# First-tile start-up: one shared prologue schedule interleaving weight splits, piece fills, row splits and turns on ACT, DVE and PE, with later weight batches moved

A Trainium2 kernel in raw Bass, reviewed for correctness before it was run.

## The reference

~~~python
import numpy as np
import jax
import jax.numpy as jnp
def _softmax(x, axis=-1):
    return jax.nn.softmax(x, axis=axis)
def _gelu(x):
    return jax.nn.gelu(x, approximate=True)
def _silu(x):
    return jax.nn.silu(x)
def _sigmoid(x):
    return jax.nn.sigmoid(x)
def _layernorm(x, axis=-1, eps=1e-05):
    m = jnp.mean(x, axis=axis, keepdims=True)
    v = jnp.var(x, axis=axis, keepdims=True)
    return (x - m) / jnp.sqrt(v + eps)
def _scatter_add(tgt, idx, src, axis=0):
    return tgt.at[idx].add(src)
def _segment_sum(src, seg, n):
    return jax.ops.segment_sum(src, seg, n)
kernel_name = 'mk_dlrm_tower_d1_rec_r8_f53d0b'
def setup_inputs(seed: int=0):
    np.random.seed(seed)
    _w = jnp.asarray
    def _rec_inputs():
        import jax
        import jax.numpy as jnp
        _tk = jax.random.key(seed)
        dense_ctx = jax.random.normal(jax.random.fold_in(_tk, 190), (2048, 16), jnp.float32)
        ids = jnp.stack([jax.random.randint(jax.random.fold_in(_tk, 200 + f), (2048,), 0, v, jnp.int32) for f, v in enumerate([12500, 1000, 12500, 12500, 1250, 1250, 12500, 1250, 12500, 1000, 12500, 125000, 125000, 125000, 1000, 1250, 1250, 1250, 1250, 1000, 125000, 125000, 12500, 125000, 1000, 12500, 1000, 1250, 12500, 1000, 12500, 1000, 1000, 12500, 12500, 1000, 1250, 12500, 1250, 1000])], axis=1)
        tbl_0 = 0.05 * jax.random.normal(jax.random.fold_in(_tk, 500 + 0), (12500, 32), jnp.float32)
        tbl_1 = 0.05 * jax.random.normal(jax.random.fold_in(_tk, 500 + 1), (1000, 32), jnp.float32)
        tbl_2 = 0.05 * jax.random.normal(jax.random.fold_in(_tk, 500 + 2), (12500, 32), jnp.float32)
        tbl_3 = 0.05 * jax.random.normal(jax.random.fold_in(_tk, 500 + 3), (12500, 32), jnp.float32)
        tbl_4 = 0.05 * jax.random.normal(jax.random.fold_in(_tk, 500 + 4), (1250, 32), jnp.float32)
        tbl_5 = 0.05 * jax.random.normal(jax.random.fold_in(_tk, 500 + 5), (1250, 32), jnp.float32)
        tbl_6 = 0.05 * jax.random.normal(jax.random.fold_in(_tk, 500 + 6), (12500, 32), jnp.float32)
        tbl_7 = 0.05 * jax.random.normal(jax.random.fold_in(_tk, 500 + 7), (1250, 32), jnp.float32)
        tbl_8 = 0.05 * jax.random.normal(jax.random.fold_in(_tk, 500 + 8), (12500, 32), jnp.float32)
        tbl_9 = 0.05 * jax.random.normal(jax.random.fold_in(_tk, 500 + 9), (1000, 32), jnp.float32)
        tbl_10 = 0.05 * jax.random.normal(jax.random.fold_in(_tk, 500 + 10), (12500, 32), jnp.float32)
        tbl_11 = 0.05 * jax.random.normal(jax.random.fold_in(_tk, 500 + 11), (125000, 32), jnp.float32)
        tbl_12 = 0.05 * jax.random.normal(jax.random.fold_in(_tk, 500 + 12), (125000, 32), jnp.float32)
        tbl_13 = 0.05 * jax.random.normal(jax.random.fold_in(_tk, 500 + 13), (125000, 32), jnp.float32)
        tbl_14 = 0.05 * jax.random.normal(jax.random.fold_in(_tk, 500 + 14), (1000, 32), jnp.float32)
        tbl_15 = 0.05 * jax.random.normal(jax.random.fold_in(_tk, 500 + 15), (1250, 32), jnp.float32)
        tbl_16 = 0.05 * jax.random.normal(jax.random.fold_in(_tk, 500 + 16), (1250, 32), jnp.float32)
        tbl_17 = 0.05 * jax.random.normal(jax.random.fold_in(_tk, 500 + 17), (1250, 32), jnp.float32)
        tbl_18 = 0.05 * jax.random.normal(jax.random.fold_in(_tk, 500 + 18), (1250, 32), jnp.float32)
        tbl_19 = 0.05 * jax.random.normal(jax.random.fold_in(_tk, 500 + 19), (1000, 32), jnp.float32)
        tbl_20 = 0.05 * jax.random.normal(jax.random.fold_in(_tk, 500 + 20), (125000, 32), jnp.float32)
        tbl_21 = 0.05 * jax.random.normal(jax.random.fold_in(_tk, 500 + 21), (125000, 32), jnp.float32)
        tbl_22 = 0.05 * jax.random.normal(jax.random.fold_in(_tk, 500 + 22), (12500, 32), jnp.float32)
        tbl_23 = 0.05 * jax.random.normal(jax.random.fold_in(_tk, 500 + 23), (125000, 32), jnp.float32)
        tbl_24 = 0.05 * jax.random.normal(jax.random.fold_in(_tk, 500 + 24), (1000, 32), jnp.float32)
        tbl_25 = 0.05 * jax.random.normal(jax.random.fold_in(_tk, 500 + 25), (12500, 32), jnp.float32)
        tbl_26 = 0.05 * jax.random.normal(jax.random.fold_in(_tk, 500 + 26), (1000, 32), jnp.float32)
        tbl_27 = 0.05 * jax.random.normal(jax.random.fold_in(_tk, 500 + 27), (1250, 32), jnp.float32)
        tbl_28 = 0.05 * jax.random.normal(jax.random.fold_in(_tk, 500 + 28), (12500, 32), jnp.float32)
        tbl_29 = 0.05 * jax.random.normal(jax.random.fold_in(_tk, 500 + 29), (1000, 32), jnp.float32)
        tbl_30 = 0.05 * jax.random.normal(jax.random.fold_in(_tk, 500 + 30), (12500, 32), jnp.float32)
        tbl_31 = 0.05 * jax.random.normal(jax.random.fold_in(_tk, 500 + 31), (1000, 32), jnp.float32)
        tbl_32 = 0.05 * jax.random.normal(jax.random.fold_in(_tk, 500 + 32), (1000, 32), jnp.float32)
        tbl_33 = 0.05 * jax.random.normal(jax.random.fold_in(_tk, 500 + 33), (12500, 32), jnp.float32)
        tbl_34 = 0.05 * jax.random.normal(jax.random.fold_in(_tk, 500 + 34), (12500, 32), jnp.float32)
        tbl_35 = 0.05 * jax.random.normal(jax.random.fold_in(_tk, 500 + 35), (1000, 32), jnp.float32)
        tbl_36 = 0.05 * jax.random.normal(jax.random.fold_in(_tk, 500 + 36), (1250, 32), jnp.float32)
        tbl_37 = 0.05 * jax.random.normal(jax.random.fold_in(_tk, 500 + 37), (12500, 32), jnp.float32)
        tbl_38 = 0.05 * jax.random.normal(jax.random.fold_in(_tk, 500 + 38), (1250, 32), jnp.float32)
        tbl_39 = 0.05 * jax.random.normal(jax.random.fold_in(_tk, 500 + 39), (1000, 32), jnp.float32)
        _rk = jax.random.fold_in(_tk, 7)
        W_top1 = 0.0354441 * jax.random.normal(jax.random.fold_in(_tk, 801), (796, 512), jnp.float32)
        W_top2 = 0.0441942 * jax.random.normal(jax.random.fold_in(_tk, 802), (512, 256), jnp.float32)
        W_top3 = 0.0625 * jax.random.normal(jax.random.fold_in(_tk, 803), (256, 1), jnp.float32)
        b_top1 = jnp.zeros((512,), jnp.float32)
        b_top2 = jnp.zeros((256,), jnp.float32)
        return (dense_ctx, ids, tbl_0, tbl_1, tbl_2, tbl_3, tbl_4, tbl_5, tbl_6, tbl_7, tbl_8, tbl_9, tbl_10, tbl_11, tbl_12, tbl_13, tbl_14, tbl_15, tbl_16, tbl_17, tbl_18, tbl_19, tbl_20, tbl_21, tbl_22, tbl_23, tbl_24, tbl_25, tbl_26, tbl_27, tbl_28, tbl_29, tbl_30, tbl_31, tbl_32, tbl_33, tbl_34, tbl_35, tbl_36, tbl_37, tbl_38, tbl_39, W_top1, b_top1, W_top2, b_top2, W_top3)
    dense_ctx, ids, tbl_0, tbl_1, tbl_2, tbl_3, tbl_4, tbl_5, tbl_6, tbl_7, tbl_8, tbl_9, tbl_10, tbl_11, tbl_12, tbl_13, tbl_14, tbl_15, tbl_16, tbl_17, tbl_18, tbl_19, tbl_20, tbl_21, tbl_22, tbl_23, tbl_24, tbl_25, tbl_26, tbl_27, tbl_28, tbl_29, tbl_30, tbl_31, tbl_32, tbl_33, tbl_34, tbl_35, tbl_36, tbl_37, tbl_38, tbl_39, W_top1, b_top1, W_top2, b_top2, W_top3 = _rec_inputs()
    def _L0_rec_setup():
        import jax, jax.numpy as jnp
        import numpy as np
        NUM_FIELDS = 40
        _I_IDX, _J_IDX = np.triu_indices(NUM_FIELDS, k=1)
        key = jax.random.key(seed)
        k1, k2 = jax.random.split(key)
        batch, num_fields, embed_dim = (1024, NUM_FIELDS, 32)
        num_interactions = num_fields * (num_fields - 1) // 2
        embeddings = jax.random.normal(k1, (batch, num_fields, embed_dim), dtype=jnp.float32)
        W = jax.random.normal(k2, (num_interactions, embed_dim, embed_dim), dtype=jnp.float32)
        return {'embeddings': embeddings, 'W': W}
    _L0_rec_all = _L0_rec_setup()
    _L0_rec_in = {k: v for k, v in _L0_rec_all.items() if k in ('W',)}
    del _L0_rec_all
    return {'dense_ctx': dense_ctx, 'ids': ids, 'tbl_0': tbl_0, 'tbl_1': tbl_1, 'tbl_2': tbl_2, 'tbl_3': tbl_3, 'tbl_4': tbl_4, 'tbl_5': tbl_5, 'tbl_6': tbl_6, 'tbl_7': tbl_7, 'tbl_8': tbl_8, 'tbl_9': tbl_9, 'tbl_10': tbl_10, 'tbl_11': tbl_11, 'tbl_12': tbl_12, 'tbl_13': tbl_13, 'tbl_14': tbl_14, 'tbl_15': tbl_15, 'tbl_16': tbl_16, 'tbl_17': tbl_17, 'tbl_18': tbl_18, 'tbl_19': tbl_19, 'tbl_20': tbl_20, 'tbl_21': tbl_21, 'tbl_22': tbl_22, 'tbl_23': tbl_23, 'tbl_24': tbl_24, 'tbl_25': tbl_25, 'tbl_26': tbl_26, 'tbl_27': tbl_27, 'tbl_28': tbl_28, 'tbl_29': tbl_29, 'tbl_30': tbl_30, 'tbl_31': tbl_31, 'tbl_32': tbl_32, 'tbl_33': tbl_33, 'tbl_34': tbl_34, 'tbl_35': tbl_35, 'tbl_36': tbl_36, 'tbl_37': tbl_37, 'tbl_38': tbl_38, 'tbl_39': tbl_39, 'W_top1': W_top1, 'b_top1': b_top1, 'W_top2': W_top2, 'b_top2': b_top2, 'W_top3': W_top3, 'L0_rec_W': _L0_rec_in['W']}
def reference(dense_ctx, ids, tbl_0, tbl_1, tbl_2, tbl_3, tbl_4, tbl_5, tbl_6, tbl_7, tbl_8, tbl_9, tbl_10, tbl_11, tbl_12, tbl_13, tbl_14, tbl_15, tbl_16, tbl_17, tbl_18, tbl_19, tbl_20, tbl_21, tbl_22, tbl_23, tbl_24, tbl_25, tbl_26, tbl_27, tbl_28, tbl_29, tbl_30, tbl_31, tbl_32, tbl_33, tbl_34, tbl_35, tbl_36, tbl_37, tbl_38, tbl_39, W_top1, b_top1, W_top2, b_top2, W_top3, L0_rec_W):
    import jax
    import jax.numpy as jnp
    def _L0_rec_ref(embeddings, W):
        import jax, jax.numpy as jnp
        import numpy as np
        NUM_FIELDS = 40
        _I_IDX, _J_IDX = np.triu_indices(NUM_FIELDS, k=1)
        vi = embeddings[:, _I_IDX, :]
        vj = embeddings[:, _J_IDX, :]
        return jnp.einsum('bke,kef,bkf->bk', vi, W, vj)
    e = jnp.stack([tbl_0[ids[:, 0]], tbl_1[ids[:, 1]], tbl_2[ids[:, 2]], tbl_3[ids[:, 3]], tbl_4[ids[:, 4]], tbl_5[ids[:, 5]], tbl_6[ids[:, 6]], tbl_7[ids[:, 7]], tbl_8[ids[:, 8]], tbl_9[ids[:, 9]], tbl_10[ids[:, 10]], tbl_11[ids[:, 11]], tbl_12[ids[:, 12]], tbl_13[ids[:, 13]], tbl_14[ids[:, 14]], tbl_15[ids[:, 15]], tbl_16[ids[:, 16]], tbl_17[ids[:, 17]], tbl_18[ids[:, 18]], tbl_19[ids[:, 19]], tbl_20[ids[:, 20]], tbl_21[ids[:, 21]], tbl_22[ids[:, 22]], tbl_23[ids[:, 23]], tbl_24[ids[:, 24]], tbl_25[ids[:, 25]], tbl_26[ids[:, 26]], tbl_27[ids[:, 27]], tbl_28[ids[:, 28]], tbl_29[ids[:, 29]], tbl_30[ids[:, 30]], tbl_31[ids[:, 31]], tbl_32[ids[:, 32]], tbl_33[ids[:, 33]], tbl_34[ids[:, 34]], tbl_35[ids[:, 35]], tbl_36[ids[:, 36]], tbl_37[ids[:, 37]], tbl_38[ids[:, 38]], tbl_39[ids[:, 39]]], axis=1)
    z = _L0_rec_ref(e, L0_rec_W)
    z = z.reshape(z.shape[0], -1)
    h = jnp.concatenate([z, dense_ctx], axis=1)
    h = jnp.maximum(h @ W_top1 + b_top1, 0.0)
    h = jnp.maximum(h @ W_top2 + b_top2, 0.0)
    y = h @ W_top3
    return y
_drawn_inputs = setup_inputs
def setup_inputs(seed=0):
    import zlib
    import numpy as np
    out = dict(_drawn_inputs(seed))
    spreads = {'b_top1': (0.0, 0.1), 'b_top2': (0.0, 0.1)}
    factors = {}
    for name, (base, spread) in spreads.items():
        noise = np.random.default_rng([zlib.crc32(name.encode()), seed]).standard_normal(out[name].shape)
        drawn = base * np.exp(spread * noise) if base else spread * noise
        out[name] = jnp.asarray(drawn.astype(out[name].dtype))
    for name, factor in factors.items():
        out[name] = (out[name] * factor).astype(out[name].dtype)
    return out
~~~

## The kernel before

This version passed the check below.

~~~python
import numpy as np
import concourse.bass as bass
from concourse import mybir
from contextlib import ExitStack
FP32 = mybir.dt.float32
FP32R = mybir.dt.float32r
INT32 = mybir.dt.int32
ALU = mybir.AluOpType
ACT = mybir.ActivationFunctionType
P = 128
BATCH, FIELDS, DIM = 2048, 40, 32
DENSE, HID1, HID2 = 16, 512, 256
PAIRS = FIELDS * (FIELDS - 1) // 2
HALVES = 2
TB = HALVES * P
TILES = BATCH // TB
PER = P // DIM
STAGES = FIELDS // PER
LEFTS = FIELDS - 1
GROUPS = [(c, m) for c in range(STAGES) for m in range(c + 1)]
NG = len(GROUPS)
GROUPS_BEFORE = [c * (c + 1) // 2 for c in range(STAGES + 1)]
Z_SLOTS = P // (PER * PER)
Z_BLOCKS = -(-NG // Z_SLOTS)
SCRATCH = 3072
PROD_SLOTS = 3
EARLY_FROM = 16
TURNS = 3
def lefts(c, m):
    return [i for i in range(PER * m, PER * m + PER) if i < PER * c + PER - 1]
def first_stage(i):
    return (i + 1) // PER
def chunk_at(i, c):
    return sum(STAGES - first_stage(x) for x in range(i)) + c - first_stage(i)
CHUNKS = chunk_at(LEFTS - 1, STAGES - 1) + 1
def pair(i, j):
    return i * FIELDS - i * (i + 1) // 2 + j - i - 1
def new_lefts(c):
    return [i for i in range(PER * c - 1, PER * c + PER - 1) if i >= 0]
PE_BATCHES = 4
BATCH_ORDER = [0, 1, 4, 2, 5, 3, 6, 7, 8, 9]
PARTS_BEFORE = {0: 3}
PARTS_AFTER = {0: 6, 1: 7, 3: 8, 6: 9}
PREPARE = {2: (0, (1, 1, 2)), 3: (1, (3, 3, 4)), 4: (4, (6, 7, 8)), 5: (8, (11, 12, 13)),
           6: (14, (17, 18, 19)), 7: (21, (24, 25, 26)), 8: (28, (32, 33, 34)), 9: (37, (41, 42, 43)),
           STAGES: (45, (48, 49, 50)), STAGES + 1: (49, (52, 53, 54))}
AHEAD = 2
PARTS_AT = {at: c for c, (at, _) in PREPARE.items()}
def pieces(c):
    width = STAGES - c
    parts = -(-width // PER)
    cuts = [width * x // parts for x in range(parts + 1)]
    return [(i, a, b - a) for i in new_lefts(c) for a, b in zip(cuts, cuts[1:])]
PIECES = [(c, *piece) for c in range(PE_BATCHES) for piece in pieces(c)]
PIECES_TO = [sum(x[0] <= c for x in PIECES) for c in range(PE_BATCHES)]
def jobs_of(first, last):
    jobs = {k: [] for k in range(NG)}
    if first:
        for c, groups in ((2, (0,)), (3, (1, 2))):
            for p in range(PIECES_TO[c - 1], PIECES_TO[c]):
                at = groups[(p - PIECES_TO[c - 1]) * len(groups) // len(pieces(c))]
                jobs[at].append(("piece", p, 0))
    for c, (_, groups) in PREPARE.items():
        if c < STAGES or not last:
            for x, k in enumerate(groups):
                jobs[k].append(("turn", c, x))
    for t in range(Z_BLOCKS - 1):
        for m in range(HID1 // P):
            jobs[Z_SLOTS * (t + 1) + 3 + m].append(("hid1", t, m))
    if not first:
        for m in range(HID1 // P):
            jobs[2 + m].append(("hid1", Z_BLOCKS - 1, m))
        for k, job in ((14, ("hid2", 0, 0)), (15, ("hid2", 0, 1)), (19, ("hid2", 1, 0)),
                       (20, ("hid2", 1, 1)), (25, ("out", 0, 0))):
            jobs[k].append(job)
    return jobs
JOBS = {(first, last): jobs_of(first, last) for first, last in ((True, False), (False, False), (False, True))}
TAIL = HID2 // P + 1
def z_rows():
    rows = np.full((P, Z_BLOCKS), PAIRS + DENSE, np.int32)
    for k, (c, m) in enumerate(GROUPS):
        for i in lefts(c, m):
            for s in range(PER):
                if PER * c + s > i:
                    rows[P // PER * (i % PER) + PER * (k % Z_SLOTS) + s, k // Z_SLOTS] = pair(i, PER * c + s)
    for d in range(DENSE):
        rows[P // PER * (d // PER) + PER * (Z_SLOTS - 1) + d % PER, Z_BLOCKS - 1] = PAIRS + d
    return rows
def constants():
    ones = np.zeros((P, Z_SLOTS, P // PER), np.float32)
    for p in range(P):
        for r in range(Z_SLOTS):
            ones[p, r, PER * r + p // DIM] = 1.0
    copy2 = np.zeros((PER, DIM, PER + 2, DIM), np.float32)
    for e in range(DIM):
        copy2[:, e, 2:4, e] = 1.0
    return {"ident": np.eye(P, dtype=np.float32), "ones": ones, "z_rows": z_rows(),
            "copy2": copy2.reshape(P, (PER + 2) * DIM)}
def dlrm_tower_kernel(nc, ids, tables, dense, w_pairs, w_top1, b_top1, w_top2, b_top2, w_top3,
                      ident_in, ones_in, z_rows_in, copy2_in, out):
    ids_v = ids.rearrange("(t h p) f -> p t h f", p=P, h=HALVES)
    dense_v = dense.rearrange("(t h p) (a d) -> t h p a d", p=P, h=HALVES, a=PER)
    out_v = out.rearrange("(t b) o -> t o b", b=TB)
    w2_v = w_top2.rearrange("(t p) n -> p t n", p=P)
    w_v = w_pairs.rearrange("k e f -> e k f")
    ctx = ExitStack()
    with ctx:
        def sb(name, shape, dt=FP32):
            return ctx.enter_context(nc.sbuf_tensor(name, shape, dt))
        def pb(name, shape):
            return ctx.enter_context(nc.psum_tensor(name, shape, FP32))
        def sem(name):
            return ctx.enter_context(nc.semaphore(name))
        w_split = sb("w_split", [P, CHUNKS, P], FP32R)
        w1 = sb("w1", [P, Z_BLOCKS, HID1])
        w3 = sb("w3", [P, HID2 // P])
        b1 = sb("b1", [P, HID1 // P])
        b2 = sb("b2", [P, HID2 // P])
        ident_r = sb("ident_r", [P, P], FP32R)
        ident = ident_r[:, :].bitcast(FP32)
        ones = sb("ones_sb", [P, Z_SLOTS, P // PER])
        rows_sb = sb("rows_sb", [P, Z_BLOCKS], INT32)
        ids_all = sb("ids_all", [P, TILES, HALVES, FIELDS], INT32)
        wide = [(STAGES - c) * P for c in range(STAGES)]
        raw, lo = {}, {}
        with ExitStack() as early:
            early.enter_context(nc.sbuf_tensor("before_raw", [P, EARLY_FROM, TB], FP32))
            for c in range(PE_BATCHES):
                raw[c] = early.enter_context(nc.sbuf_tensor(f"w_raw{c}", [P, wide[c]], FP32))
            w_hi_odd = early.enter_context(nc.sbuf_tensor("w_hi_odd", [P, wide[1]], FP32R))
        with ExitStack() as early:
            early.enter_context(nc.sbuf_tensor("before_lo", [P, EARLY_FROM, TB], FP32))
            for c in range(PE_BATCHES):
                lo[c] = early.enter_context(nc.sbuf_tensor(f"w_lo{c}", [P, wide[c]], FP32R))
        stack = sb("stack", [P, LEFTS, TB], FP32R)
        w_raw = [sb(f"w_raw_slot{x}", [P, wide[PE_BATCHES + x]]) for x in range(2)]
        with nc.sbuf_tensor("w_hi_even", [P, wide[0]], FP32R) as w_hi_even:
            pass
        h2_y = sb("h2_y", [P, wide[0]])
        w_hi = [sb(f"w_hi_slot{x}", [P, wide[PE_BATCHES + x]], FP32R) for x in range(2)]
        hi = {c: (w_hi_odd if c % 2 else w_hi_even) for c in range(PE_BATCHES)}
        for c in range(PE_BATCHES, STAGES):
            raw[c], lo[c], hi[c] = w_raw[c % 2], w_raw[c % 2], w_hi[c % 2]
        copy2 = sb("copy2_sb", [P, (PER + 2) * DIM], FP32R)
        ids_now = sb("ids_now", [P, HALVES, FIELDS], INT32)
        rows = sb("rows", [P, STAGES, HALVES, PER * DIM])
        hilo = sb("hilo", [P, 2, HALVES * PER, 2, 2, DIM], FP32R)
        right = sb("right", [P, 3, TB])
        prod = sb("prod", [P, PROD_SLOTS, PER, TB])
        dense_pad = sb("dense_pad", [P, HALVES, PER, P // PER])
        z = sb("z", [P, 2, TB])
        h1 = sb("h1", [P, HID1 // P, TB])
        h2 = h2_y[:, 0:HID2 // P * TB].rearrange("p (m b) -> p m b", b=TB)
        y = h2_y[0:1, HID2 // P * TB:HID2 // P * TB + TB]
        w2 = [w_raw[x][:, 0:2 * HID2].rearrange("p (t n) -> p t n", n=HID2) for x in range(2)]
        copy2_raw = prod[:, 0, 0, 0:(PER + 2) * DIM]
        ident_raw = prod[:, 0, 1, 0:P]
        t_ps = [pb(f"t_ps{s}", [P, PER, TB]) for s in range(2)]
        z_ps = pb("z_ps", [P, 2, TB])
        h1_ps = pb("h1_ps", [P, HID1 // P, TB])
        piece_ps = [h1_ps[:, 2 * x:2 * x + 2, :].rearrange("p m b -> p (m b)") for x in range(2)]
        aux_ps = pb("aux_ps", [P, 2, TB])
        ids_loaded = sem("ids_loaded")
        consts_loaded = sem("consts_loaded")
        mlp_loaded = sem("mlp_loaded")
        rows_loaded = sem("rows_loaded")
        w1_zeroed = sem("w1_zeroed")
        w1_loaded = sem("w1_loaded")
        raw_zeroed = sem("raw_zeroed")
        dense_zeroed = sem("dense_zeroed")
        dense_loaded = sem("dense_loaded")
        copy2_loaded = sem("copy2_loaded")
        copy2_ready = sem("copy2_ready")
        raw_loaded = [sem(f"raw_loaded{c}") for c in range(PE_BATCHES + 2)]
        raw_loaded += [raw_loaded[PE_BATCHES + c % 2] for c in range(PE_BATCHES + 2, STAGES)]
        lo_placed = [sem(f"lo_placed{x}") for x in range(2)]
        hi_placed = [sem(f"hi_placed{x}") for x in range(2)]
        piece_filled = sem("piece_filled")
        piece_taken = sem("piece_taken")
        w_hi_made = sem("w_hi_made")
        w_lo_made = sem("w_lo_made")
        ids_copied = sem("ids_copied")
        stages_begun = sem("stages_begun")
        gathered = [sem(f"gathered{c}") for c in range(STAGES)]
        hi_ready = sem("hi_ready")
        hilo_ready = sem("hilo_ready")
        turned = sem("turned")
        turn_taken = sem("turn_taken")
        t_ready = sem("t_ready")
        prod_ready = sem("prod_ready")
        prod_used = sem("prod_used")
        z_whole = sem("z_whole")
        z_taken = sem("z_taken")
        z_used = sem("z_used")
        h1_taken = sem("h1_taken")
        tail_filled = sem("tail_filled")
        tail_taken = sem("tail_taken")
        y_free = sem("y_free")
        y_stored = sem("y_stored")
        block = ctx.enter_context(nc.Block())
        MLP_LOADS = 5
        STAGE_INC = 16 * PER * HALVES
        STAGE_TURNS = STAGES * TURNS
        def right_slot(c):
            return 2 if c % STAGES == 1 else c % STAGES % 2
        def right_before(c):
            return {1: GROUPS_BEFORE[2] - NG, 0: GROUPS_BEFORE[9] - NG, 3: 0}.get(
                c % STAGES, GROUPS_BEFORE[c % STAGES - 1]) + c // STAGES * NG
        def before(c):
            return [x for x in range(PE_BATCHES, c) if x % 2 == c % 2] if c > PE_BATCHES + 1 else []
        def batch(c):
            for i in new_lefts(c):
                q = i + 1 - PER * c
                yield i, q, slice(q * DIM, (q + 1) * DIM)
        def raw_loads(c):
            return sum(16 * len(new_lefts(x)) for x in before(c) + [c])
        def placed(c):
            return 2 * raw_loads(c)
        def made(c):
            return BATCH_ORDER.index(c) + 1
        def load_batch(queue, c):
            for i, q, at in batch(c):
                queue.dma_start(
                    raw[c][at, q * DIM:(STAGES - c) * P].rearrange("e (k f) -> e k f", f=DIM),
                    w_v[:, pair(i, i + 1):pair(i, i + 1) + FIELDS - 1 - i, :],
                ).then_inc(raw_loaded[c], 16)
        @block.sync
        def _(sp):
            sp.dma_start(ids_all[:, :, :, :], ids_v).then_inc(ids_loaded, 16)
            def place_batch(c):
                sp.wait_ge(w_lo_made, made(c))
                for part, of, to in ((1, lo[c][:, :], lo_placed),
                                     (0, hi[c][:, :].bitcast(FP32), hi_placed)):
                    for i, _, at in batch(c):
                        for q in (2 * part, 2 * part + 1):
                            sp.dma_start(w_split[q * DIM:(q + 1) * DIM, chunk_at(i, c):
                                                 chunk_at(i, STAGES - 1) + 1, :].bitcast(FP32),
                                         of[at, 0:(STAGES - c) * P].rearrange("p (c x) -> p c x", x=P),
                                         ).then_inc(to[c % 2], 16)
            def load_dense(n):
                for h in range(HALVES):
                    sp.dma_start(dense_pad[:, h, :, P // PER - PER:P // PER],
                                 dense_v[n, h]).then_inc(dense_loaded, 16)
            sp.wait_ge(raw_zeroed, 1)
            load_batch(sp, 0)
            sp.wait_ge(raw_zeroed, 2)
            for c in BATCH_ORDER[1:PE_BATCHES + 2]:
                load_batch(sp, c)
            sp.wait_ge(dense_zeroed, 1)
            load_dense(0)
            for c in range(PE_BATCHES, STAGES):
                place_batch(c)
                if c + 2 < STAGES:
                    sp.wait_ge(lo_placed[c % 2], placed(c))
                    load_batch(sp, c + 2)
            for c in (STAGES - 2, STAGES - 1):
                sp.wait_ge(lo_placed[c % 2], placed(c))
                sp.dma_start(w2[c % 2], w2_v[:, 2 * (c % 2):2 * (c % 2) + 2, :]).then_inc(mlp_loaded, 16)
            with sp.Fori(1, TILES) as n:
                sp.wait_ge(z_whole, n)
                load_dense(n)
                sp.wait_ge(tail_taken, n * TAIL)
                sp.dma_start(out_v[n - 1], y).then_inc(y_stored, 16)
                sp.wait_ge(y_stored, n * 16)
                sp.sem_inc(y_free, 1)
            sp.wait_ge(tail_taken, TILES * TAIL)
            sp.dma_start(out_v[TILES - 1], y).then_inc(y_stored, 16)
            sp.wait_ge(y_stored, 16 * TILES)
        @block.gpsimd
        def _(pool):
            pool.wait_ge(ids_loaded, 16)
            def copy_ids(n, half):
                fields = slice(half * FIELDS // 2, (half + 1) * FIELDS // 2)
                nc.gpsimd.tensor_copy(ids_now[:, :, fields], ids_all[:, n, :, fields]).then_inc(ids_copied, 1)
                pool.wait_ge(ids_copied, n * 2 + half + 1)
            def tile(n, first):
                for c in range(STAGES):
                    if c in (0, 2):
                        half = c // 2
                        if not first:
                            for x in range(half * STAGES // 2, (half + 1) * STAGES // 2):
                                pool.wait_ge(gathered[x], n * STAGE_INC)
                        copy_ids(n, half)
                    if not first:
                        pool.wait_ge(turned, n * STAGE_TURNS + TURNS * (c + 1) - STAGE_TURNS)
                    pool.sem_inc(stages_begun, 1)
                    for f in range(PER):
                        for h in range(HALVES):
                            field = PER * c + f
                            nc.gpsimd.indirect_dma_start(
                                rows[:, c, h, f * DIM:(f + 1) * DIM], None, tables[field],
                                bass.IndirectOffsetOnAxis(ap=ids_now[:, h, field:field + 1], axis=0),
                            ).then_inc(gathered[c], 16)
                    if first and c == 2:
                        pool.wait_ge(rows_loaded, 16)
                        pool.wait_ge(w1_zeroed, 1)
                        for t in range(Z_BLOCKS):
                            nc.gpsimd.indirect_dma_start(
                                w1[:, t, :], None, w_top1,
                                bass.IndirectOffsetOnAxis(ap=rows_sb[:, t:t + 1], axis=0),
                                bounds_check=PAIRS + DENSE - 1, oob_is_err=False,
                            ).then_inc(w1_loaded, 16)
            tile(0, True)
            with pool.Fori(1, TILES) as n:
                tile(n, False)
        @block.scalar
        def _(act):
            act.dma_start(ident_raw, ident_in).then_inc(copy2_loaded, 16)
            act.dma_start(ones[:, :, :], ones_in).then_inc(consts_loaded, 16)
            act.dma_start(copy2_raw, copy2_in).then_inc(copy2_loaded, 16)
            act.dma_start(rows_sb[:, :], z_rows_in).then_inc(rows_loaded, 16)
            def load_mlp():
                with nc.allow_non_contiguous_dma(reason="a few columns of 128 values"):
                    act.dma_start(w3[:, :], w_top3.rearrange("(t p) o -> p (t o)", p=P)).then_inc(mlp_loaded, 16)
                    act.dma_start(b1[:, :], b_top1.rearrange("(t p) -> p t", p=P)).then_inc(mlp_loaded, 16)
                    act.dma_start(b2[:, :], b_top2.rearrange("(t p) -> p t", p=P)).then_inc(mlp_loaded, 16)
            def weights_hi(c):
                act.wait_ge(raw_loaded[c], raw_loads(c))
                if before(c):
                    act.wait_ge(hi_placed[c % 2], placed(before(c)[-1]))
                elif c in (2, 3):
                    act.wait_ge(piece_filled, PIECES_TO[c - 2])
                nc.scalar.activation(hi[c][:, 0:wide[c]], raw[c][:, 0:wide[c]], ACT.Copy).then_inc(w_hi_made, 1)
            def take_piece(p):
                c, i, first, chunks = PIECES[p]
                at = chunk_at(i, c) + first
                act.wait_ge(piece_filled, p + 1)
                nc.scalar.activation(w_split[:, at:at + chunks, :].rearrange("p c x -> p (c x)"),
                                     piece_ps[p % 2][:, 0:chunks * P], ACT.Copy).then_inc(piece_taken, 1)
            def rows_hi(n, c, fresh):
                act.wait_ge(gathered[c % STAGES], n * STAGE_INC + STAGE_INC * (1 + c // STAGES))
                if not fresh:
                    act.wait_ge(turned, n * STAGE_TURNS + TURNS * (c - 1))
                src = rows[:, c % STAGES].rearrange("p h (f e) -> p (h f) e", e=DIM)
                nc.scalar.activation(hilo[:, c % 2, :, :, 0, :],
                                     src.unsqueeze(2).to_broadcast([P, HALVES * PER, 2, DIM]),
                                     ACT.Copy).then_inc(hi_ready, 1)
            def take_turn(n, c, x, fresh):
                act.wait_ge(turned, n * STAGE_TURNS + TURNS * c + x + 1)
                if x < TURNS - 1:
                    i = PER * (c % STAGES) + 2 * x
                    wide = min(2, LEFTS - i)
                    nc.scalar.activation(stack[:, i:i + wide, :], aux_ps[:, 0:wide, :],
                                         ACT.Copy).then_inc(turn_taken, 1)
                else:
                    if not fresh:
                        act.wait_ge(prod_ready, n * NG + right_before(c))
                    nc.scalar.activation(right[:, right_slot(c), :], aux_ps[:, 0, :],
                                         ACT.Copy).then_inc(turn_taken, 1)
            def take_z(n, first, t):
                if t < Z_BLOCKS - 1:
                    act.wait_ge(prod_used, n * NG + Z_SLOTS * (t + 1))
                else:
                    act.wait_ge(z_whole, n + 1)
                if t >= 2:
                    act.wait_ge(z_used, n * Z_BLOCKS + t - 1)
                elif not first:
                    act.wait_ge(z_used, n * Z_BLOCKS)
                nc.scalar.activation(z[:, t % 2, :], z_ps[:, 0, :], ACT.Copy).then_inc(z_taken, 1)
            def take_h1(n):
                act.wait_ge(z_used, n * Z_BLOCKS)
                for m in range(HID1 // P):
                    last = nc.scalar.activation(h1[:, m, :], h1_ps[:, m, :], ACT.Relu, bias=b1[:, m:m + 1])
                last.then_inc(h1_taken, 1)
            def take_tail(n, kind, m):
                act.wait_ge(tail_filled, n * TAIL + (m + 1 if kind == "hid2" else TAIL) - TAIL)
                if kind == "hid2":
                    nc.scalar.activation(h2[:, m, :], aux_ps[:, 0, :], ACT.Relu,
                                         bias=b2[:, m:m + 1]).then_inc(tail_taken, 1)
                else:
                    act.wait_ge(y_free, n)
                    nc.scalar.activation(y, aux_ps[0:1, 0, :], ACT.Copy).then_inc(tail_taken, 1)
            def tile(n, first, last):
                if not first:
                    take_z(n - 1, False, Z_BLOCKS - 1)
                for k, (c, m) in enumerate(GROUPS):
                    if first and k in PARTS_BEFORE:
                        weights_hi(PARTS_BEFORE[k])
                    if k in PARTS_AT and not (last and PARTS_AT[k] >= STAGES):
                        rows_hi(n, PARTS_AT[k], fresh=False)
                    for kind, x, y_ in JOBS[first, last][k]:
                        if kind == "piece":
                            take_piece(x)
                        elif kind == "turn":
                            take_turn(n, x, y_, fresh=first and x == 3)
                        elif kind == "hid1" and x == Z_BLOCKS - 1 and y_ == HID1 // P - 1:
                            take_h1(n)
                        elif kind == "out" or (kind == "hid2" and y_ == 1):
                            take_tail(n, kind, x)
                    if k > 0 and k % Z_SLOTS == 0:
                        take_z(n, first, k // Z_SLOTS - 1)
                    if first and k in PARTS_AFTER:
                        weights_hi(PARTS_AFTER[k])
            act.wait_ge(copy2_loaded, 32)
            nc.scalar.activation(ident_r[:, :], ident_raw, ACT.Copy)
            nc.scalar.activation(copy2[:, :], copy2_raw, ACT.Copy).then_inc(copy2_ready, 1)
            weights_hi(0)
            weights_hi(1)
            for p in range(PIECES_TO[0]):
                take_piece(p)
            weights_hi(4)
            rows_hi(0, 0, fresh=True)
            load_mlp()
            for x in range(TURNS):
                take_turn(0, 0, x, fresh=True)
            weights_hi(2)
            for p in range(PIECES_TO[0], PIECES_TO[1]):
                take_piece(p)
            weights_hi(5)
            rows_hi(0, 1, fresh=True)
            for x in range(TURNS):
                take_turn(0, 1, x, fresh=True)
            tile(0, True, False)
            act.wait_ge(mlp_loaded, 16 * MLP_LOADS)
            with act.Fori(1, TILES - 1) as n:
                tile(n, False, False)
            tile(TILES - 1, False, True)
            take_z(TILES - 1, False, Z_BLOCKS - 1)
            take_h1(TILES)
            for kind, m in [("hid2", m) for m in range(HID2 // P)] + [("out", 0)]:
                take_tail(TILES, kind, m)
        @block.vector
        def _(dve):
            nc.vector.memset(raw[0][0:DIM, P:wide[0]], 0.0)
            nc.vector.memset(raw[0][:, 0:P], 0.0).then_inc(raw_zeroed, 1)
            for c in range(1, PE_BATCHES + 2):
                last = nc.vector.memset(raw[c][:, 0:P], 0.0)
            last.then_inc(raw_zeroed, 1)
            nc.vector.memset(dense_pad[:, :, :, :], 0.0).then_inc(dense_zeroed, 1)
            nc.vector.memset(w1[:, :, :], 0.0).then_inc(w1_zeroed, 1)
            dve.sem_inc(y_free, 1)
            def weights_lo(c):
                dve.wait_ge(w_hi_made, made(c))
                nc.vector.tensor_tensor(lo[c][:, 0:wide[c]], raw[c][:, 0:wide[c]],
                                        hi[c][:, 0:wide[c]].bitcast(FP32), ALU.subtract).then_inc(w_lo_made, 1)
            def rows_lo(n, c):
                dve.wait_ge(hi_ready, n * STAGES + c + 1)
                src = rows[:, c % STAGES].rearrange("p h (f e) -> p (h f) e", e=DIM)
                nc.vector.tensor_tensor(hilo[:, c % 2, :, :, 1, :],
                                        src.unsqueeze(2).to_broadcast([P, HALVES * PER, 2, DIM]),
                                        hilo[:, c % 2, :, :, 0, :].bitcast(FP32),
                                        ALU.subtract).then_inc(hilo_ready, 1)
            def tile(n, first, last):
                for k, (c, m) in enumerate(GROUPS):
                    if m == 0:
                        dve.wait_ge(turn_taken, n * STAGE_TURNS + TURNS * (c + 1))
                    g = len(lefts(c, m))
                    dve.wait_ge(t_ready, n * NG + k + 1)
                    if k >= PROD_SLOTS:
                        dve.wait_ge(prod_used, n * NG + k + 1 - PROD_SLOTS)
                    elif k == 0 and not first:
                        dve.wait_ge(prod_used, n * NG)
                    nc.vector.tensor_tensor(
                        prod[:, k % PROD_SLOTS, 0:g, :], t_ps[k % 2][:, 0:g, :],
                        right[:, right_slot(c), :].unsqueeze(1).to_broadcast([P, g, TB]),
                        ALU.mult).then_inc(prod_ready, 1)
                    if first and k in PARTS_BEFORE:
                        weights_lo(PARTS_BEFORE[k])
                    if k in PARTS_AT and not (last and PARTS_AT[k] >= STAGES):
                        rows_lo(n, PARTS_AT[k])
                    if first and k in PARTS_AFTER:
                        weights_lo(PARTS_AFTER[k])
            weights_lo(0)
            weights_lo(1)
            weights_lo(4)
            rows_lo(0, 0)
            weights_lo(2)
            weights_lo(5)
            rows_lo(0, 1)
            tile(0, True, False)
            with dve.Fori(1, TILES - 1) as n:
                tile(n, False, False)
            tile(TILES - 1, False, True)
        @block.tensor
        def _(pe):
            def fill_piece(p):
                c, i, first, chunks = PIECES[p]
                q = i + 1 - PER * c
                at, cols = slice(q * DIM, (q + 1) * DIM), slice(first * P, (first + chunks) * P)
                if p == 0 or PIECES[p - 1][0] != c:
                    pe.wait_ge(w_lo_made, made(c))
                if p >= 2:
                    pe.wait_ge(piece_taken, p - 1)
                to = piece_ps[p % 2][:, 0:chunks * P]
                nc.tensor.matmul(to, copy2[at, 2 * DIM:(PER + 2) * DIM], hi[c][at, cols],
                                 start=True, stop=False, tile_position=(q * DIM, 0))
                nc.tensor.matmul(to, copy2[at, 0:P], lo[c][at, cols],
                                 start=False, stop=True, tile_position=(q * DIM, 0),
                                 ).then_inc(piece_filled, 1)
            def transform(n, first, k):
                c, m = GROUPS[k]
                if m == 0:
                    pe.wait_ge(turn_taken, n * STAGE_TURNS + TURNS * c + TURNS - 1)
                    if first:
                        if c < PE_BATCHES:
                            pe.wait_ge(piece_taken, PIECES_TO[c])
                        else:
                            pe.wait_ge(lo_placed[c % 2], placed(c))
                            pe.wait_ge(hi_placed[c % 2], placed(c))
                if k >= 2:
                    pe.wait_ge(prod_ready, n * NG + k - 1)
                elif not first:
                    pe.wait_ge(prod_ready, n * NG)
                for i in lefts(c, m):
                    last = nc.tensor.matmul(t_ps[k % 2][:, i % PER, :], w_split[:, chunk_at(i, c), :],
                                            stack[:, i, :], start=True, stop=True)
                last.then_inc(t_ready, 1)
            def sum_products(n, first, k):
                c, m = GROUPS[k]
                t, z_slot = divmod(k, Z_SLOTS)
                pe.wait_ge(prod_ready, n * NG + k + 1)
                if z_slot == 0 and not (first and t == 0):
                    pe.wait_ge(z_taken, n * Z_BLOCKS + t)
                in_block = range(Z_SLOTS * t, min(Z_SLOTS * t + Z_SLOTS, NG))
                for i in lefts(c, m):
                    a = i % PER
                    at = [x for x in in_block if len(lefts(*GROUPS[x])) > a]
                    last = nc.tensor.matmul(
                        z_ps[a * DIM:(a + 1) * DIM, 0, :], ones[:, z_slot, :], prod[:, k % PROD_SLOTS, a, :],
                        start=(k == at[0]), stop=(k == at[-1] and t < Z_BLOCKS - 1),
                        tile_position=(0, a * DIM))
                last.then_inc(prod_used, 1)
            def add_dense(n):
                pe.wait_ge(dense_loaded, n * 16 * HALVES + 16 * HALVES)
                for h in range(HALVES):
                    for a in range(PER):
                        last = nc.tensor.matmul(
                            z_ps[a * DIM:(a + 1) * DIM, 0, h * P:(h + 1) * P],
                            dense_pad[:, h, a, :], ident, start=False, stop=(h == HALVES - 1),
                            tile_position=(0, a * DIM))
                last.then_inc(z_whole, 1)
            def turn(n, c, x):
                pe.wait_ge(hilo_ready, n * STAGES + c + 1)
                src_c, i = c % STAGES, PER * (c % STAGES) + 2 * x
                if x < TURNS - 1:
                    for d in range(min(2, LEFTS - i)):
                        for h in range(HALVES):
                            src = hilo[:, c % 2, h * PER + 2 * x + d].rearrange("p r q e -> p (r q e)")
                            last = nc.tensor.transpose(
                                aux_ps[:, d, h * P:(h + 1) * P].bitcast(FP32R), src, ident_r[:, :])
                else:
                    for h in range(HALVES):
                        last = nc.tensor.transpose(aux_ps[:, 0, h * P:(h + 1) * P],
                                                   rows[:, src_c, h, :], ident)
                last.then_inc(turned, 1)
            def hid1(t, m):
                return nc.tensor.matmul(h1_ps[:, m, :], w1[:, t, m * P:(m + 1) * P], z[:, t % 2, :],
                                        start=(t == 0 and m % 2 == 0), stop=(t == Z_BLOCKS - 1),
                                        skip_group_check=True)
            def hid2(m, half):
                for t in (2 * half, 2 * half + 1):
                    last = nc.tensor.matmul(aux_ps[:, 0, :], w2[half][:, t % 2, m * P:(m + 1) * P], h1[:, t, :],
                                            start=(t == 0), stop=(t == HID1 // P - 1))
                return last
            def out_row():
                for t in range(HID2 // P):
                    last = nc.tensor.matmul(aux_ps[0:1, 0, :], w3[:, t:t + 1], h2[:, t, :],
                                            start=(t == 0), stop=(t == HID2 // P - 1))
                return last
            def first_layer(n, first, t, m):
                if m == 0:
                    if first and t == 0:
                        pe.wait_ge(w1_loaded, 16 * Z_BLOCKS)
                    pe.wait_ge(z_taken, n * Z_BLOCKS + t + 1)
                    if t == 0 and not first:
                        pe.wait_ge(h1_taken, n)
                last = hid1(t, m)
                if m == HID1 // P - 1:
                    last.then_inc(z_used, 1)
            def tail(n, kind, m, half):
                if kind == "hid2":
                    if m == 0 and half == 0:
                        pe.wait_ge(h1_taken, n)
                    elif half == 0:
                        pe.wait_ge(tail_taken, n * TAIL + m - TAIL)
                    last = hid2(m, half)
                    if half == 1:
                        last.then_inc(tail_filled, 1)
                else:
                    pe.wait_ge(tail_taken, n * TAIL - 1)
                    out_row().then_inc(tail_filled, 1)
            def tile(n, first, last_tile):
                tail_before = False
                taken = 0
                for k, (c, m) in enumerate(GROUPS):
                    transform(n, first, k)
                    if k >= 2:
                        sum_products(n, first, k - 2)
                    elif k == 0 and not first:
                        sum_products(n - 1, False, NG - 1)
                        add_dense(n - 1)
                    for kind, x, y_ in JOBS[first, last_tile][k]:
                        if kind == "piece":
                            fill_piece(x)
                        elif kind == "turn":
                            pe.wait_ge(turn_taken, n * STAGE_TURNS + TURNS * x + y_)
                            if tail_before:
                                pe.wait_ge(tail_taken, n * TAIL + taken - TAIL)
                                tail_before = False
                            turn(n, x, y_)
                        elif kind == "hid1":
                            if x == Z_BLOCKS - 1:
                                pe.wait_ge(z_taken, n * Z_BLOCKS)
                                last = hid1(x, y_)
                                if y_ == HID1 // P - 1:
                                    last.then_inc(z_used, 1)
                            else:
                                first_layer(n, first, x, y_)
                        else:
                            if not tail_before:
                                turns = sum(j[0] == "turn" for kk in range(k + 1)
                                            for j in JOBS[first, last_tile][kk])
                                pe.wait_ge(turn_taken, n * STAGE_TURNS + TURNS * AHEAD + turns)
                            tail(n, kind, x, y_)
                            tail_before = True
                            taken = x + 1 if kind == "hid2" else TAIL
                sum_products(n, first, NG - 2)
            pe.wait_ge(consts_loaded, 16)
            pe.wait_ge(copy2_ready, 1)
            for c in range(AHEAD):
                for p in range(PIECES_TO[c - 1] if c else 0, PIECES_TO[c]):
                    fill_piece(p)
                for x in range(TURNS):
                    if c or x:
                        pe.wait_ge(turn_taken, TURNS * c + x)
                    turn(0, c, x)
            tile(0, True, False)
            pe.wait_ge(mlp_loaded, 16 * MLP_LOADS)
            with pe.Fori(1, TILES - 1) as n:
                tile(n, False, False)
            tile(TILES - 1, False, True)
            sum_products(TILES - 1, False, NG - 1)
            add_dense(TILES - 1)
            pe.wait_ge(z_taken, TILES * Z_BLOCKS)
            for m in range(HID1 // P):
                last = hid1(Z_BLOCKS - 1, m)
            last.then_inc(z_used, 1)
            pe.wait_ge(turn_taken, TILES * STAGE_TURNS)
            for m in range(HID2 // P):
                for half in range(2):
                    tail(TILES, "hid2", m, half)
            tail(TILES, "out", 0, 0)
def kernel(**inputs):
    import concourse.bacc as bacc
    from concourse.bass_utils import run_bass_kernel_spmd
    nc = bacc.Bacc("TRN2", target_bir_lowering=False, num_devices=1, dynamic_dma_scratch_size=SCRATCH)
    names = ["ids"] + [f"tbl_{f}" for f in range(FIELDS)] + [
        "dense_ctx", "L0_rec_W", "W_top1", "b_top1", "W_top2", "b_top2", "W_top3"]
    arrays = {f"in_{name}": np.ascontiguousarray(inputs[name]) for name in names}
    arrays |= {f"const_{name}": a for name, a in constants().items()}
    args = [nc.dram_tensor(name, a.shape, mybir.dt.from_np(a.dtype), kind="ExternalInput").ap()
            for name, a in arrays.items()]
    out = nc.dram_tensor("out", (BATCH, 1), FP32, kind="ExternalOutput").ap()
    dlrm_tower_kernel(nc, args[0], args[1:1 + FIELDS], *args[1 + FIELDS:], out)
    r = run_bass_kernel_spmd(nc, [arrays], core_ids=[0])
    return r.results[0]["out"]
~~~

## The change

The change replaces three hand-written start-up sequences with a single list, `PROLOGUE`, that the scalar, vector and tensor engines all walk. Small handfuls of piece copies for batches 0, 1 and 2 go between the weight splits, the row splits and the transposes, so that PE and ACT have work while the other steps wait on loads and gathers. Batch 3's pieces are spread over the first three groups of tile 0, weight batches 8 and 9 are prepared later (after groups 6 and 12), and the small MLP loads are issued after the prologue.

~~~diff
--- before.py
+++ after.py
@@ -39,9 +39,9 @@
     return [i for i in range(PER * c - 1, PER * c + PER - 1) if i >= 0]
 PE_BATCHES = 4
 BATCH_ORDER = [0, 1, 4, 2, 5, 3, 6, 7, 8, 9]
 PARTS_BEFORE = {0: 3}
-PARTS_AFTER = {0: 6, 1: 7, 3: 8, 6: 9}
+PARTS_AFTER = {0: 6, 1: 7, 6: 8, 12: 9}
 PREPARE = {2: (0, (1, 1, 2)), 3: (1, (3, 3, 4)), 4: (4, (6, 7, 8)), 5: (8, (11, 12, 13)),
            6: (14, (17, 18, 19)), 7: (21, (24, 25, 26)), 8: (28, (32, 33, 34)), 9: (37, (41, 42, 43)),
            STAGES: (45, (48, 49, 50)), STAGES + 1: (49, (52, 53, 54))}
 AHEAD = 2
@@ -52,15 +52,24 @@
     cuts = [width * x // parts for x in range(parts + 1)]
     return [(i, a, b - a) for i in new_lefts(c) for a, b in zip(cuts, cuts[1:])]
 PIECES = [(c, *piece) for c in range(PE_BATCHES) for piece in pieces(c)]
 PIECES_TO = [sum(x[0] <= c for x in PIECES) for c in range(PE_BATCHES)]
+def prologue():
+    piece = iter(range(PIECES_TO[2]))
+    def some(n):
+        return [("piece", p, 0) for p, _ in zip(piece, range(n))]
+    steps = [("weights", 0, 0), ("weights", 1, 0)] + some(4) + [("weights", 4, 0)] + some(2)
+    steps += [("rows", 0, 0)] + some(3)
+    steps += [("turn", 0, 0)] + some(2) + [("turn", 0, 1), ("weights", 2, 0)] + some(2) + [("turn", 0, 2)]
+    steps += some(2) + [("weights", 5, 0)] + some(2) + [("rows", 1, 0)] + some(4)
+    steps += [("turn", 1, 0)] + some(3) + [("turn", 1, 1)] + some(3) + [("turn", 1, 2)] + some(2)
+    return steps
+PROLOGUE = prologue()
 def jobs_of(first, last):
     jobs = {k: [] for k in range(NG)}
     if first:
-        for c, groups in ((2, (0,)), (3, (1, 2))):
-            for p in range(PIECES_TO[c - 1], PIECES_TO[c]):
-                at = groups[(p - PIECES_TO[c - 1]) * len(groups) // len(pieces(c))]
-                jobs[at].append(("piece", p, 0))
+        for p in range(PIECES_TO[2], PIECES_TO[3]):
+            jobs[(p - PIECES_TO[2]) * 3 // len(pieces(3))].append(("piece", p, 0))
     for c, (_, groups) in PREPARE.items():
         if c < STAGES or not last:
             for x, k in enumerate(groups):
                 jobs[k].append(("turn", c, x))
@@ -393,24 +402,18 @@
                         weights_hi(PARTS_AFTER[k])
             act.wait_ge(copy2_loaded, 32)
             nc.scalar.activation(ident_r[:, :], ident_raw, ACT.Copy)
             nc.scalar.activation(copy2[:, :], copy2_raw, ACT.Copy).then_inc(copy2_ready, 1)
-            weights_hi(0)
-            weights_hi(1)
-            for p in range(PIECES_TO[0]):
-                take_piece(p)
-            weights_hi(4)
-            rows_hi(0, 0, fresh=True)
+            for kind, x, y_ in PROLOGUE:
+                if kind == "weights":
+                    weights_hi(x)
+                elif kind == "rows":
+                    rows_hi(0, x, fresh=True)
+                elif kind == "piece":
+                    take_piece(x)
+                else:
+                    take_turn(0, x, y_, fresh=True)
             load_mlp()
-            for x in range(TURNS):
-                take_turn(0, 0, x, fresh=True)
-            weights_hi(2)
-            for p in range(PIECES_TO[0], PIECES_TO[1]):
-                take_piece(p)
-            weights_hi(5)
-            rows_hi(0, 1, fresh=True)
-            for x in range(TURNS):
-                take_turn(0, 1, x, fresh=True)
             tile(0, True, False)
             act.wait_ge(mlp_loaded, 16 * MLP_LOADS)
             with act.Fori(1, TILES - 1) as n:
                 tile(n, False, False)
@@ -459,15 +462,13 @@
                     if k in PARTS_AT and not (last and PARTS_AT[k] >= STAGES):
                         rows_lo(n, PARTS_AT[k])
                     if first and k in PARTS_AFTER:
                         weights_lo(PARTS_AFTER[k])
-            weights_lo(0)
-            weights_lo(1)
-            weights_lo(4)
-            rows_lo(0, 0)
-            weights_lo(2)
-            weights_lo(5)
-            rows_lo(0, 1)
+            for kind, x, _ in PROLOGUE:
+                if kind == "weights":
+                    weights_lo(x)
+                elif kind == "rows":
+                    rows_lo(0, x)
             tile(0, True, False)
             with dve.Fori(1, TILES - 1) as n:
                 tile(n, False, False)
             tile(TILES - 1, False, True)
@@ -616,15 +617,15 @@
                             taken = x + 1 if kind == "hid2" else TAIL
                 sum_products(n, first, NG - 2)
             pe.wait_ge(consts_loaded, 16)
             pe.wait_ge(copy2_ready, 1)
-            for c in range(AHEAD):
-                for p in range(PIECES_TO[c - 1] if c else 0, PIECES_TO[c]):
-                    fill_piece(p)
-                for x in range(TURNS):
-                    if c or x:
-                        pe.wait_ge(turn_taken, TURNS * c + x)
-                    turn(0, c, x)
+            for kind, x, y_ in PROLOGUE:
+                if kind == "piece":
+                    fill_piece(x)
+                elif kind == "turn":
+                    if x or y_:
+                        pe.wait_ge(turn_taken, TURNS * x + y_)
+                    turn(0, x, y_)
             tile(0, True, False)
             pe.wait_ge(mlp_loaded, 16 * MLP_LOADS)
             with pe.Fori(1, TILES - 1) as n:
                 tile(n, False, False)
~~~

## The check

The check is the build for the chip, then a run in the instruction-level simulator with its race detector on. The run must end, and the outputs must be finite and agree with the reference within bounds. The ways it can end:

A. it passes
B. a data race: two accesses to the same memory (SBUF, PSUM or DRAM) that nothing orders, a PSUM bank conflict among them
C. a semaphore race: a wait that different increments can meet, or an increment or clear that is not ordered with a wait and can change what the wait sees
D. deadlock or hang: instructions wait on each other for ever, whether the build finds the cycle, the simulator stops, or the run times out
E. NaN or inf turns up in an output or on the way
F. wrong values: finite, but they differ from the reference by more than the check allows
G. a read of memory that was never written or still holds another tile's data, or an access out of bounds
H. the build refuses the kernel: no space, an operand or instruction that the hardware rules do not allow, or a check of the builder such as low-precision accumulation
I. the chip stops the program with an error

## The review, before the run

**Piece numbering.** `pieces(c)` gives 9, 12, 8 and 8 pieces for c = 0..3, so `PIECES_TO = [9, 21, 29, 37]`. The prologue must emit pieces 0..28, in order and without gaps. The handfuls are 4, 2, 3, 2, 2, 2, 2, 4, 3, 3, 2, which total 29, so the budget is right on paper.

**How the handfuls are drawn.** This is the place that deserves the least trust: `[("piece", p, 0) for p, _ in zip(piece, range(n))]`, where `piece` is one iterator shared by all calls. `zip` asks its arguments left to right. After n pairs it takes one more value from `piece`, then finds `range(n)` exhausted and stops. That extra value is discarded. The calls therefore yield:
- `some(4)`: 0, 1, 2, 3; 4 is lost.
- `some(2)`: 5, 6; 7 is lost.
- `some(3)`: 8, 9, 10; 11 is lost.
- Four calls of `some(2)`: 12–13, 15–16, 18–19, 21–22; 14, 17, 20 and 23 are lost.
- `some(4)`: 24–27; 28 is lost.
- The last three calls yield nothing.

Only 21 of the 29 pieces are scheduled.

**Counts against waits.** Both sides use the piece number as the semaphore value. ACT's `take_piece` has `act.wait_ge(piece_filled, p + 1)`. PE's `fill_piece` has `pe.wait_ge(piece_taken, p - 1)`.
- Pieces 0..3 run normally: `piece_filled` = 4, `piece_taken` = 4.
- PE fills piece 5. It needs `piece_taken >= 4`, which holds, and `piece_filled` becomes 5.
- ACT does `weights_hi(4)` and then `take_piece(5)`, which needs `piece_filled >= 6`. The value is 5.
- PE goes to `fill_piece(6)`, which needs `piece_taken >= 5`. The value is 4.

Neither semaphore has another incrementer, so PE and ACT wait on each other. DVE stops in `rows_lo(0, 0)` on `hi_ready`. SP stops in `place_batch(5)` on `w_lo_made >= 5`, with 3 reached. Pool stops in tile 1 on `turned`. Even without this cycle, `pe.wait_ge(piece_taken, PIECES_TO[c])` for c = 2 would ask for 29 pieces.

**Races before that point.**
- PSUM `piece_ps`: piece 5 reuses half 1 after piece 3. Its wait for `piece_taken >= 4` covers that read.
- `w_split`: ACT writes the chunks of lefts 0..2, while SP's placement of batch 4 writes the chunks of lefts 15..18. They are disjoint.
- `weights_hi(4)` now precedes later pieces, but it touches only `w_raw_slot0` and `w_hi_slot0`, which no piece reads.
- `lo[4]` written over `raw[4]`: still ordered by `w_hi_made` and `w_lo_made`.

**Other edits checked.**
- Weight order in the prologue is 0, 1, 4, 2, 5, then 3, 6, 7, 8, 9. It matches `BATCH_ORDER`, so `made(c)` holds.
- Turns: each engine walks the same order, and PE's `turn_taken` wait of `TURNS * x + y_` is the old value.
- With a gapless list, `weights_hi(2)` comes after 11 pieces (needs 9 filled) and `weights_hi(3)` after 29 (needs 21). The reuse of `w_hi_even` and `w_hi_odd` would be safe.
- Batch 3 pieces: `(p - 29) * 3 // 8` gives groups 0, 1, 2, before c = 3 starts at group 6.
- Batches 8 and 9 after groups 6 and 12 still precede their first use at groups 36 and 45. SP's placements depend only on `w_lo_made` and DMA completions.
- `load_mlp` later: the first use waits for `mlp_loaded >= 80` after tile 0.
- Allocations, shapes, dtypes and arithmetic are unchanged, so space, operand rules and numerics are not suspects.

**Chances.** A 2%, B 1%, C 1%, D 94%, E 0%, F 1%, G 0%, H 1%, I 0%.

Forecast: D

## The result

The version deadlocked.

~~~text
DeadlockException: Deadlock detected!
simulate(): machine quiescent with 27 timeline(s) still parked — deadlock:
  core 0 I-104: parked on SemWait { wait: SyncWait { sync_type: semaphore, id: 124, ant_name: Some("w_lo_made"), wait_mode: sem_ge_imm, wait_value: Some(5), wait_reg: None }, receive_overhead_ns: 0 }
  core 0 I-1484: parked on SemWait { wait: SyncWait { sync_type: semaphore, id: 137, ant_name: Some("hi_ready"), wait_mode: sem_ge_imm, wait_value: Some(1), wait_reg: None }, receive_overhead_ns: 7 }
  core 0 I-1486: parked on DeviceAcquire { device: Engine { engine: DVE, component: WAIT_STAGE }, role: OTHER, parts: DeviceParts { mask: 65535, mode: 0 } }
  core 0 I-1488: parked on DeviceAcquire { device: Engine { engine: DVE, component: WAIT_STAGE }, role: OTHER, parts: DeviceParts { mask: 65535, mode: 0 } }
  core 0 I-1490: parked on DeviceAcquire { device: Engine { engine: DVE, component: WAIT_STAGE }, role: OTHER, parts: DeviceParts { mask: 65535, mode: 0 } }
  core 0 I-1492: parked on DeviceAcquire { device: Engine { engine: DVE, component: WAIT_STAGE }, role: OTHER, parts: DeviceParts { mask: 65535, mode: 0 } }
  core 0 I-2257: parked on DeviceAcquire { device: Engine { engine: PE, component: WAIT_STAGE }, role: OTHER, parts: DeviceParts { mask: 65535, mode: 0 } }
  core 0 I-2257: parked on SemWait { wait: SyncWait { sync_type: semaphore, id: 122, ant_name: Some("piece_taken"), wait_mode: sem_ge_imm, wait_value: Some(5), wait_reg: None }, receive_overhead_ns: 29 }
  core 0 I-2258: parked on DeviceAcquire { device: Engine { engine: PE, component: WAIT_STAGE }, role: OTHER, parts: DeviceParts { mask: 65535, mode: 0 } }
  core 0 I-2260: parked on DeviceAcquire { device: Engine { engine: PE, component: WAIT_STAGE }, role: OTHER, parts: DeviceParts { mask: 65535, mode: 0 } }
  core 0 I-2261: parked on DeviceAcquire { device: Engine { engine: PE, component: WAIT_STAGE }, role: OTHER, parts: DeviceParts { mask: 65535, mode: 0 } }
  core 0 I-2263: parked on DeviceAcquire { device: Engine { engine: PE, component: WAIT_STAGE }, role: OTHER, parts: DeviceParts { mask: 65535, mode: 0 } }
  core 0 I-551: parked on SemWait { wait: SyncWait { sync_type: semaphore, id: 139, ant_name: Some("turned"), wait_mode: sem_ge_reg, wait_value: None, wait_reg: Some("Pool_tmp_548") }, receive_overhead_ns: 8 }
  core 0 I-867: parked on SemWait { wait: SyncWait { sync_type: semaphore, id: 121, ant_name: Some("piece_filled"), wait_mode: sem_ge_imm, wait_value: Some(6), wait_reg: None }, receive_overhead_ns: 8 }
[cut]
~~~

## The repair

A later version passed the same check. Against the failing version:

~~~diff
--- before.py
+++ after.py
@@ -56,7 +56,7 @@
 def prologue():
     piece = iter(range(PIECES_TO[2]))
     def some(n):
-        return [("piece", p, 0) for p, _ in zip(piece, range(n))]
+        return [("piece", p, 0) for _, p in zip(range(n), piece)]
     steps = [("weights", 0, 0), ("weights", 1, 0)] + some(4) + [("weights", 4, 0)] + some(2)
     steps += [("rows", 0, 0)] + some(3)
     steps += [("turn", 0, 0)] + some(2) + [("turn", 0, 1), ("weights", 2, 0)] + some(2) + [("turn", 0, 2)]
~~~

## Why

**The fault.** `prologue()` draws its pieces with `[("piece", p, 0) for p, _ in zip(piece, range(n))]`, where `piece` is one iterator shared by every call of `some`. `zip` asks its first argument first. After n pairs it takes one more value from `piece`, then finds `range(n)` empty and stops, so that value is lost.

With `PIECES_TO` = 9, 21, 29, 37, the calls yield 0–3, 5–6, 8–10, 12–13, 15–16, 18–19, 21–22 and 24–27. Pieces 4, 7, 11, 14, 17, 20, 23 and 28 are lost, and the last three calls yield nothing. `PROLOGUE` holds 21 pieces instead of 29.

ACT and PE walk the same list, so they agree on which pieces to handle. What breaks is that both use the piece number as a semaphore count: `act.wait_ge(piece_filled, p + 1)` and `pe.wait_ge(piece_taken, p - 1)`. Each step adds only one, so a gap in the numbers leaves the counts behind.

**The order of events.**
- ACT in code order: `take_piece` 0, 1, 2, 3, then `weights_hi(4)`, `take_piece(5)`, `take_piece(6)`, `rows_hi(0, 0, fresh=True)`.
- PE in code order: `fill_piece` 0, 1, 2, 3, 5, 6.
- After piece 3 both semaphores stand at 4. `fill_piece(5)` needs `piece_taken` >= 4, runs, and is the fifth fill, so `piece_filled` becomes 5.
- ACT reaches `take_piece(5)` and needs `piece_filled` >= 6. The sixth increment belongs to `fill_piece(6)`, which comes next on PE.
- PE reaches `fill_piece(6)` and needs `piece_taken` >= 5. The fifth increment belongs to `take_piece(5)`, the very instruction at which ACT stands.

These are the two waits in the message: `piece_filled` at 6 (I-867) and `piece_taken` at 5 (I-2257). The others follow from them:
- DVE waits for `hi_ready` at 1 in `rows_lo(0, 0)`, since ACT never reaches its row split.
- SP waits for `w_lo_made` at 5 in `place_batch(5)`. Batches 0, 1 and 4 have brought it to 3.
- Pool waits for `turned` with a register value, which fits its `Fori` loop after tile 0.
- The `DeviceAcquire` lines name the wait stages of DVE and PE. One carries the stopped instruction's own number, I-2257; the others are instructions queued behind the stopped ones.

**The repair.** The only line changed is `return [("piece", p, 0) for _, p in zip(range(n), piece)]`. Now `range(n)` is asked first. When it is empty, `zip` stops before touching `piece`, and nothing is lost. The handfuls sum to 4+2+3+2+2+2+2+4+3+3+2 = 29, so pieces 0 to 28 appear once each, in order. Every `p + 1` and `p - 1` then again equals a true count.

This cures the fault rather than quieting the check. Relaxing the waits alone (not run) would have left the chunks of eight pieces in `w_split` without their copy. The later version differs in this line alone and passed, so the moved weight batches, the spread of batch 3's pieces and the later `load_mlp()` had no part in the failure.

**Not settled.** The message is cut after 14 of 27 parked timelines. Nothing shown says what would have followed had only this first cycle been avoided.

## On a chip

The same instruction streams would be expected to hang on a chip too, because the cycle lies in the semaphore values written in the code and no other instruction increments `piece_filled` or `piece_taken`. The Trainium skill, "Debugging Trainium Hangs", names an unsatisfiable set of semaphore waits as a usual cause of hangs; no chip run is shown.

## The review in hindsight

The forecast and the cause were right. The deciding step was refusing to stop at the sum: after noting that the handfuls "total 29", the review walked `zip(piece, range(n))` argument by argument and found the discarded value. It then carried the gap into both waits and reached the values that the tool printed: 6 for `piece_filled`, 5 for `piece_taken`, and 5 for `w_lo_made` on SP.

One side remark is weaker than it sounds: "Even without this cycle, `pe.wait_ge(piece_taken, PIECES_TO[c])` for c = 2 would ask for 29 pieces." Batch 3's eight pieces are issued in groups 0 to 2, before c = 2 begins at group 3, and they raise the same semaphore. If the per-piece waits were out of the way, 21 + 8 = 29 would meet that wait with the wrong pieces; the wait for 37 at c = 3 would be the one that could not be met. Neither case was run, and the forecast did not rest on it.

## What to carry to other kernels

When a schedule is built by Python code that draws from a shared iterator, write out the generated list and check that it has no gaps; adding up the requested sizes is not enough. `zip(iterator, range(n))` loses one value in each call that finds the iterator with a value left after its n pairs, and `zip(range(n), iterator)` does not. Where an item's number doubles as a semaphore value, a gap in the numbers breaks the count even though all engines walk the same list.
